# A change to a kernel

A Trainium2 kernel in raw Bass. Each change is traced through the code before it is run; then its result is given, and at the end why.

## The inputs

From the reference program:

~~~python
kernel_name = 'mk_metaformer_d1_conv_nchw1024_d4a4d3'
~~~

The reference program's inputs, by name, type and shape:

~~~text
x: float32 [1, 1024, 64, 64]
L0_conv_log_A: float32 [64]
L0_conv_dt_w: float32 [1, 64]
L0_conv_dt_b: float32 [1]
L0_conv_ln_w: float32 [64, 64]
L0_conv_ln_b: float32 [64, 64]
L0_ffn_in_proj_w: float32 [4096, 1024]
L0_ffn_conv1d_w: float32 [2048, 1, 4]
L0_ffn_conv1d_bias: float32 [2048]
L0_ffn_x_proj_w: float32 [96, 2048]
L0_ffn_dt_proj_w: float32 [2048, 64]
L0_ffn_dt_proj_bias: float32 [2048]
L0_ffn_A_log: float32 [2048, 16]
L0_ffn_D: float32 [2048]
L0_ffn_conv1d_b_w: float32 [2048, 1, 4]
L0_ffn_conv1d_b_bias: float32 [2048]
L0_ffn_x_proj_b_w: float32 [96, 2048]
L0_ffn_dt_proj_b_w: float32 [2048, 64]
L0_ffn_dt_proj_b_bias: float32 [2048]
L0_ffn_A_b_log: float32 [2048, 16]
L0_ffn_D_b: float32 [2048]
L0_ffn_out_proj_w: float32 [1024, 2048]
~~~

## The kernel

This version passes the check below. Parts that the changes do not touch are left out, as marked.

~~~python
from contextlib import ExitStack
import concourse.bass as bass
from concourse import mybir
F32 = mybir.dt.float32
ALU = mybir.AluOpType
ACT = mybir.ActivationFunctionType
P = 128
C = 1024
HW = 4096
ROW = 64
NT = HW // P
KT = C // P
DI = 2048
DB = DI // P
NS = 16
R = 64
XO = R + 2 * NS
T = 512
NCH = HW // T
TB = T // P
TAPS = 4
HALO = TAPS - 1
G = 4
NG = NS // G
NOUT = 6
PN = [2, 5, 8, 11]
VN = [n for n in range(NS) if n not in PN]
NV, NP = len(VN), len(PN)
NW = 4
# ... lines 30 to 35 stand in the diff
    eng.wait_ge(sem, value)
    eng.sem_inc(passed, 1)
class Scope:
    def __init__(self, nc, stage):
        self.nc, self.stage, self.stack, self.sems = nc, stage, ExitStack(), []
    def __enter__(self):
        self.stack.__enter__()
        return self
    def __exit__(self, *a):
        self.stack.__exit__(*a)
        if self.sems:
            self.nc.clear_and_free_semaphores(self.sems)
            self.nc.all_engine_barrier()
    def sb(self, name, shape):
        return self.stack.enter_context(self.nc.sbuf_tensor(f"{self.stage}_{name}", shape, F32))
    def ps(self, name, shape):
        return self.stack.enter_context(self.nc.psum_tensor(f"{self.stage}_{name}", shape, F32))
    def sem(self, name):
        self.sems.append(self.nc.alloc_semaphore(f"{self.stage}_{name}"))
        return self.sems[-1]
    def block(self):
        return self.stack.enter_context(self.nc.Block())
def stage_channel_norm(nc, passed, xn, ident, mean_w, mean_ps, x_d):
    NX = 3
    FULL, LEFT = NT // NX, NT % NX
    with Scope(nc, "n1") as sc:
# ... lines 62 to 122 left out
        def _(dve):
            def statistics(j, i):
# ... lines 125 to 128 left out
                hold(dve, chain, j * (2 * NX) + i * 2 + 1, passed)
                nc.vector.bn_aggr(mv[:, i], stats[:, i].rearrange("p a b -> p (a b)")).then_inc(chain, 1)
                dve.wait_ge(chain, j * (2 * NX) + i * 2 + 2)
                nc.vector.tensor_scalar(mv[:, i, 1:2], mv[:, i, 1:2], EPS_C, None, ALU.add).then_inc(var_ready, 1)
            def normalise(j, i):
# ... lines 134 to 136 left out
                nc.vector.tensor_scalar(xn[:, ds(j * (NX * C) + i * C, C)], xt[:, i], mv[:, i, 0:1],
                                        rstd[:, i:i + 1], ALU.subtract, ALU.mult).then_inc(normalised, 1)
# ... lines 139 to 158 left out
def stage_pixel_variance(nc, xn, mean_w, mean_ps, rstd2):
    with Scope(nc, "n2") as sc:
# ... lines 161 to 170 left out
        def _(dve):
            with dve.Fori(0, NT) as t:
                nc.vector.tensor_tensor(xn[:, ds(t * C, C)], xn[:, ds(t * C, C)], mean_ps[:],
                                        ALU.subtract).then_inc(centred, 1)
            dve.wait_ge(var_done, 1)
            nc.vector.tensor_scalar(rstd2[:], var_ps[:], EPS_HW, None, ALU.add).then_inc(chain, 1)
# ... lines 177 to 204 left out
def stage_channel_scan(nc, passed, xn, ident, rstd2, mv, x_d, lnw_d, lnb_d, dtw_d, dtb_d, loga_d):
    with Scope(nc, "n3") as sc:
        lnw, lnb, aneg = sc.sb("lnw", [P, NT]), sc.sb("lnb", [P, NT]), sc.sb("aneg", [P, NT])
        dtw, dtb, row_w = sc.sb("dtw", [P, 1]), sc.sb("dtb", [P, 1]), sc.sb("row_w", [P, P])
        xin = sc.sb("xin", [P, 2, KT, P])
        mag = sc.sb("mag", [P, 2, C])
# ... lines 211 to 214 left out
        dt_ps = sc.ps("dt_ps", [P, 2, C])
        xt = sc.ps("xt", [P, 2, C])
        par_loaded, x_loaded = sc.sem("par_loaded"), [sc.sem("x_loaded0"), sc.sem("x_loaded1")]
        scaled, normed, dt_done = sc.sem("scaled"), sc.sem("normed"), sc.sem("dt_done")
        ab_done, log_done, relu_done = sc.sem("ab_done"), sc.sem("log_done"), sc.sem("relu_done")
        sp_done, decay_done, scan_done = sc.sem("sp_done"), sc.sem("decay_done"), sc.sem("scan_done")
# ... lines 221 to 225 left out
        def _(sp):
            for dst, src in ((lnw, lnw_d), (lnb, lnb_d), (aneg, loga_d), (dtw, dtw_d), (dtb, dtb_d)):
                sp.dma_start(dst[:], src).then_inc(par_loaded, LOAD)
# ... lines 229 to 240 left out
        def _(dve):
# ... lines 242 to 245 left out
            dve.wait_ge(par_loaded, 5 * LOAD)
# ... lines 247 to 249 left out
            def affine(j):
                for s in range(2):
                    dve.wait_ge(scaled, j * 2 + s + 1)
                    nc.vector.tensor_scalar(xn[:, ds(j * (2 * C) + s * C, C)], xn[:, ds(j * (2 * C) + s * C, C)],
                                            lnw[:, ds(j * 2 + s, 1)], lnb[:, ds(j * 2 + s, 1)],
                                            ALU.mult, ALU.add).then_inc(normed, 1)
            def relu(j):
                for s in range(2):
                    dve.wait_ge(dt_done, j * 2 + s + 1)
                    dve.wait_ge(decay_done, j * 2 + s + 1)
                    nc.vector.tensor_scalar(sp_[:, s], dt_ps[:, s], dtb[:], 0.0, ALU.add,
                                            ALU.max).then_inc(relu_done, 1)
            def add_log(j):
                for s in range(2):
                    dve.wait_ge(log_done, j * 2 + s + 1)
                    dve.wait_ge(relu_done, j * 2 + s + 1)
                    nc.vector.tensor_tensor(sp_[:, s], sp_[:, s], mag[:, s], ALU.add).then_inc(sp_done, 1)
            def scan(j):
                for s in range(2):
                    dve.wait_ge(decay_done, j * 2 + s + 3)
                    dve.wait_ge(added, j * 2 + s + 1)
                    nc.vector.tensor_tensor_scan(scanned[:, s], decay[:, s], xn[:, ds(j * (2 * C) + s * C, C)], 0.0,
                                                 ALU.mult, ALU.add).then_inc(scan_done, 1)
                for s in range(2):
                    dve.wait_ge(scan_done, j * 2 + s + 3)
                    dve.wait_ge(transposed, j * 2 + s + 1)
                    nc.vector.tensor_tensor(xn[:, ds(j * (2 * C) + s * C, C)], scanned[:, s], xt[:, s],
                                            ALU.add).then_inc(added, 1)
                for s in range(2):
                    hold(dve, added, j * 2 + s + 3, passed)
# ... lines 280 to 282 left out
                for s in range(2):
                    hold(dve, chain, j * 6 + s + 1, passed)
# ... lines 285 to 302 left out
        def _(act):
            act.wait_ge(par_loaded, 5 * LOAD)
            nc.scalar.activation(aneg[:], aneg[:], ACT.Exp).then_inc(achain, 1)
            act.wait_ge(achain, 1)
            nc.scalar.mul(aneg[:], aneg[:], -1.0).then_inc(achain, 1)
            act.wait_ge(achain, 2)
            act.sem_inc(decay_done, 2)
            act.sem_inc(scan_done, 2)
            with act.Fori(0, NT // 2) as j:
                for s in range(2):
                    act.wait_ge(relu_done, j * 2 + s + 1)
                    nc.scalar.activation(mag[:, s], dt_ps[:, s], ACT.Abs, bias=dtb[:]).then_inc(ab_done, 1)
                for s in range(2):
                    act.wait_ge(ab_done, j * 4 + s + 1)
                    nc.scalar.activation(mag[:, s], mag[:, s], ACT.Exp, scale=-1.0).then_inc(ab_done, 1)
                for s in range(2):
                    act.wait_ge(ab_done, j * 4 + s + 3)
                    nc.scalar.activation(mag[:, s], mag[:, s], ACT.Ln, bias=1.0).then_inc(log_done, 1)
                for s in range(2):
                    act.wait_ge(par_loaded, 5 * LOAD)
                    act.wait_ge(sp_done, j * 2 + s + 1)
                    act.wait_ge(scan_done, j * 2 + s + 1)
                    nc.scalar.activation(decay[:, s], sp_[:, s], ACT.Exp,
                                         scale=aneg[:, ds(j * 2 + s, 1)]).then_inc(decay_done, 1)
        @block.tensor
        def _(pe):
            def dt_rows(j, ahead):
                for s in range(2):
# ... lines 331 to 333 left out
                    for h in range(2):
                        last = nc.tensor.matmul(dt_ps[:, s, h * 512:(h + 1) * 512], row_w[:],
# ... lines 336 to 351 left out
def stage_token_norm(nc, xn, ident, mv, hnT_d, x1T_d, x_pad_d):
    with Scope(nc, "n4") as sc:
# ... lines 354 to 356 left out
        zero = sc.sb("zero", [P, DB * NS])
# ... lines 358 to 376 left out
        def _(dve):
            dve.sem_inc(x_copied, 2)
            nc.vector.tensor_scalar(rstd[:], mv3[:, :, 1], EPS_T, None, ALU.add).then_inc(chain, 1)
# ... lines 380 to 390 left out
        def _(act):
# ... lines 392 to 394 left out
            with act.Fori(0, NT // 2) as j:
                for s in range(2):
                    act.wait_ge(stats_ready, 1)
                    act.wait_ge(hn_t, j * 2 + s + 1)
                    nc.scalar.activation(hn[:, s], xn[:, ds(j * (2 * C) + s * C, C)], ACT.Identity,
                                         bias=nmr[:, ds(j * 2 + s, 1)],
                                         scale=rstd[:, ds(j * 2 + s, 1)]).then_inc(normed, 1)
                for s in range(2):
                    act.wait_ge(hn_t, j * 2 + s + 3)
                    act.wait_ge(hn_stored[s], (j + 1) * LOAD)
                    nc.scalar.activation(hn_out[:, s], hn_ps[:, s], ACT.Copy).then_inc(hn_copied, 1)
# ... lines 406 to 438 left out
                    sp.dma_start(hn_v[:, :, ds(j * (2 * P) + s * P, P)],
                                 hn_out[:, s].rearrange("p (k t) -> p k t", t=P)).then_inc(hn_stored[s], LOAD)
            sp.wait_ge(zero_stored, 2 * LOAD)
            for s in range(2):
                sp.wait_ge(x_stored[s], (NT // 2 + 1) * LOAD)
                sp.wait_ge(hn_stored[s], (NT // 2 + 1) * LOAD)
def stage_scan(nc, rev, ident, hnT_d, win_d, wx_d, wdt_d, convp_d, par_d, skip_d,
               x_pad_d, xc_d, z_d, bc_d, yT_d):
    name = "bwd" if rev else "fwd"
    first = rev
    with Scope(nc, name) as sc:
        hn = sc.sb("hn", [P, KT, T])
        win = sc.sb("win", [P, 2, KT, P])
        diag = sc.sb("diag", [P, 2, TAPS, P])
        wx = sc.sb("wx", [P, 2, XO])
        convp = sc.sb("convp", [P, 2, TAPS + 1])
        x = sc.sb("x", [P, 2, T + HALO])
        xc_out = sc.sb("xc_out", [P, 2, T])
        z_out = sc.sb("z_out", [P, 2, T])
# ... lines 458 to 468 stand in the diff
        w = sc.sb("w", [P, NW, G, T])
        hc = sc.sb("hc", [P, NOUT, T])
        hs, hp = sc.sb("hs", [P, NP, T]), sc.sb("hp", [P, NP, T])
        y_out = sc.sb("y_out", [P, 2, TB, P])
        da = sc.ps("da", [P, 2, T])
        h = sc.ps("h", [P, 2, T])
        yT = sc.ps("yT", [P, TB, P])
# ... lines 476 to 489 stand in the diff
            return (NCH - 1) * T - k * T if rev else k * T
        def col(k):
            return t0(k) + HALO
        def flip(ap):
            return ap[:, ::-1] if rev else ap
        last_col = 0 if rev else T - 1
        def h_slot(n):
            if n in PN:
                return hs[:, PN.index(n)]
            return h[:, VN.index(n) % 2]
        def state_at(j, s, end, n):
            if end and s == 1:
                return state[:, n:n + 1]
            return state[:, ds(j * (2 * NS) + (s + 1) * NS + n, 1)]
        def state_before(j, s, n):
            return state[:, ds(j * (2 * NS) + s * NS + n, 1)]
        x_at = 0 if rev else HALO
        tap_at = [HALO - k if rev else k for k in range(TAPS)]
        def chunks(eng, pair, between, prologue):
# ... lines 509 to 512 left out
            with eng.Fori(0, NCH - 1) as k:
                with eng.Fori(0, DB // 2 - 1) as j:
                    pair(eng, k * (DB // 2) + j, j, a=True, b=True, k=k)
                pair(eng, k * (DB // 2) + DB // 2 - 1, DB // 2 - 1, a=True, b=True, k=k, end=True)
            with eng.Fori(0, DB // 2 - 1) as j:
                pair(eng, (NCH - 1) * (DB // 2) + j, j, a=False, b=True, k=NCH - 1)
            pair(eng, NCH * (DB // 2) - 1, DB // 2 - 1, a=False, b=True, k=NCH - 1, end=True)
# ... lines 520 to 526 left out
                (False, True): DB * stores[True, False] + DB * (NCH - 1) * stores[True, True]}
        all_stores = base[False, True] + DB * stores[False, True]
        block = sc.block()
        @block.sync
        def _(sp):
            def load_win(s, db):
                sp.dma_start(win[:, s], win_d[ds(db, 1)].rearrange("o p k d -> (o p) k d")).then_inc(win_in[s], LOAD)
            def load_hn(k):
                sp.dma_start(hn[:], hnT_d.rearrange("(k p) t -> p k t", p=P)[:, :, ds(t0(k), T)]
                             ).then_inc(S["hn_loaded"], LOAD)
            def load_a(s, db, k, with_win=True):
                if first and with_win:
                    load_win(s, db)
                if first:
                    halo = x[:, s, T:T + HALO]
                    sp.dma_start(halo, x_pad_d[ds(db * P, P), ds(col(k) + T, HALO)]).then_inc(a_in[s], LOAD)
                else:
                    sp.dma_start(x[:, s], x_pad_d[ds(db * P, P), ds(t0(k), T + HALO)]).then_inc(a_in[s], LOAD)
                sp.dma_start(wx[:, s], wx_d[ds(db, 1)].rearrange("o p k -> (o p) k")).then_inc(a_in[s], LOAD)
# ... lines 546 to 552 stand in the diff
                if not first:
                    load_win(s, db)
            def broadcast(k, ub=None, hn_chunk=None):
                hold(sp, S["proj_copied"], k + 1, S["passed"])
                sp.dma_start(bc_d[ds(k, 1)].rearrange("o n t -> (o n) t"), proj[R:XO, :]).then_inc(S["bc_stored"], LOAD)
                hold(sp, S["bc_stored"], k * LOAD + LOAD, S["passed"])
                for c, g in ((0, 0), (0, 1), (1, 0), (0, 2), (1, 1), (0, 3), (1, 2), (1, 3)):
                    if hn_chunk is not None and (c, g) == (0, 2):
                        load_hn(hn_chunk)
                    if ub is not None and c == 0:
                        hold(sp, S["w_done"], ub * NS + g * G + G, S["passed"])
                    elif ub is not None:
                        in_v, in_p = (sum(n < (g + 1) * G for n in ns) for ns in (VN, PN))
                        hold(sp, S["hc_done"], ub * NV + in_v + 2, S["passed"])
                        hold(sp, S["hp_done"], ub * NP + in_p + NP, S["passed"])
                    dst, sem = ((bcast_b, b_loaded), (bcast_c, c_loaded))[c]
                    src = bc_d[ds(k, 1)][:, c * NS + g * G:c * NS + (g + 1) * G].rearrange("o n t -> (o n) t")
                    sp.dma_start(dst[:, g * G:(g + 1) * G], src.partition_broadcast(P)).then_inc(sem[g], LOAD)
            def pair(eng, m, j, a, b, k=None, end=False, more=True):
                n = stores[a, b]
                ma = a_pair(m, b)
                ka = 0 if not b else k + 1
                start = base[a, b] + (m * (2 * n) if b and a or not b else (m - (NCH - 1) * (DB // 2)) * (2 * n))
                for s in range(2):
                    if not b and first and not end:
                        hold(sp, S["in_mm"], ma * 2 + s + 1, S["passed"])
                        load_win(s, j * 2 + s + 2)
                for s in range(2):
                    db = j * 2 + s
                    ua, ub = ma * 2 + s, m * 2 + s
# ... lines 583 to 589 stand in the diff
                        sp.dma_start(yT_d[ds(ub, 1)].rearrange("o p t d -> (o p) t d"),
                                     y_out[:, 1 - s]).then_inc(S["stored"], LOAD)
                    if a:
                        if first:
                            hold(sp, S["in_copied"], ua + 3, S["passed"])
                            sp.dma_start(x_pad_d[ds(db * P, P), ds(col(ka), T)],
                                         x[:, s, x_at:x_at + T]).then_inc(S["stored"], LOAD)
                    if a and b and end and s == 0 and (more or not first):
                        hold(sp, S["in_mm"], (ua if first else ub) + 2, S["passed"])
                        load_hn(k + 2 if first else k + 1)
                    if a:
                        hold(sp, S["xc_copied"], ua + 3, S["passed"])
                        sp.dma_start(xc_d[ds(ua, 1)].rearrange("o p k -> (o p) k"),
                                     xc_out[:, s]).then_inc(S["stored"], LOAD)
                    if a and b and end and s == 1:
                        broadcast(k + 1, ub)
                    if b:
                        if not first:
                            hold(sp, S["in_copied"], ub + 3, S["passed"])
                            sp.dma_start(z_d[ds(db * P, P), ds(t0(k), T)],
                                         z_out[:, s]).then_inc(S["stored"], LOAD)
                    hold(sp, S["stored"], start * LOAD + (s + 1) * n * LOAD, S["passed"])
                    if a:
                        hold(sp, S["proj_mm"], ua + 1, S["passed"])
                    if b:
                        hold(sp, S["exp_done"], ub * NS + (2 * NS + 1), S["passed"])
                        hold(sp, S["ud_done"], ub + 3, S["passed"])
                    if nxt2 and a and (more or not end):
                        load_a(s, db2, ka + 1 if end else ka)
                    if nxt2:
                        load_b(s, ub + 2, db2)
            def between():
                for s in range(2):
                    load_p(s, s, s)
                for s in range(2):
                    load_b(s, s, s)
# ... lines 626 to 631 stand in the diff
                load_a(s, s, 0)
            with sp.Fori(0, DB // 2 - 1) as j:
                pair(sp, j, j, a=True, b=False)
                for s in range(2):
                    load_a(s, j * 2 + s + 2, 0, with_win=False)
            pair(sp, DB // 2 - 1, DB // 2 - 1, a=True, b=False, end=True)
            between()
            with sp.Fori(0, NCH - 2) as k:
                with sp.Fori(0, DB // 2 - 1) as j:
                    pair(sp, k * (DB // 2) + j, j, a=True, b=True, k=k)
                pair(sp, k * (DB // 2) + DB // 2 - 1, DB // 2 - 1, a=True, b=True, k=k, end=True)
            for k, a in ((NCH - 2, True), (NCH - 1, False)):
                with sp.Fori(0, DB // 2 - 1) as j:
                    pair(sp, k * (DB // 2) + j, j, a=a, b=True, k=k)
                pair(sp, (k + 1) * (DB // 2) - 1, DB // 2 - 1, a=a, b=True, k=k, end=True, more=False)
            hold(sp, S["yT_copied"], NCH * DB + 1, S["passed"])
            sp.dma_start(yT_d[NCH * DB], y_out[:, 1]).then_inc(S["stored"], LOAD)
            hold(sp, S["stored"], all_stores * LOAD + LOAD, S["passed"])
        @block.tensor
        def _(pe):
            def dt_matmul(s, loads):
                pe.wait_ge(p_in[s], loads)
                nc.tensor.matmul(dt_ps[:], wdt[:, s], proj[0:R, :], start=True, stop=True).then_inc(S["dt_mm"], 1)
# ... lines 655 to 662 left out
            def convolution(s, ma, bank=dt_ps[:]):
# ... lines 664 to 678 left out
            def close_projection():
                nc.tensor.matmul(proj_ps[0:XO, :], zero[:, 0:XO], zero[:], start=False,
                                 stop=True).then_inc(S["proj_closed"], 1)
            def pair(eng, m, j, a, b, k=None, end=False):
# ... lines 683 to 694 left out
                for s in range(2):
                    ua, ub = ma * 2 + s, m * 2 + s
                    nxt = a or not (end and s == 1)
                    late = a and end and s == 1
                    hn_loads = (k + 2 if first else k + 1) * LOAD
                    with_in = a or not first
                    own_in = with_in and not (end and s == 1)
                    ahead_in = with_in and end and s == 0
                    for n in range(NS):
# ... lines 704 to 711 left out
                        if nxt and n == (LATE if late else 0):
                            pe.wait_ge(S["dt_read"], ub + 1)
                            if late:
                                pe.wait_ge(S["proj_copied"], k + 2)
# ... lines 716 to 718 left out
                            dt_matmul(1 - s, (m + s) * (NPL * LOAD) + NPL * LOAD)
                            if late:
                                open_projection()
                        if own_in and n in IN_AT:
                            if n == IN_AT[0]:
                                pe.wait_ge(S["in_copied"], (ua if first else ub) + 2)
# ... lines 725 to 727 left out
                        if ahead_in and n in IN2_AT:
                            if n == IN2_AT[0]:
                                pe.wait_ge(S["in_copied"], (ua if first else ub) + 3)
# ... lines 731 to 733 left out
                        if a and n == (0 if late else CONV):
                            if late:
                                pe.wait_ge(S["xc_copied"], ua + 2)
                            else:
                                pe.wait_ge(S["dt_read"], ub + 2)
                            convolution(s, ma)
                        if a and not late and n == PROJ:
                            projection(s, ma)
                        if late and n == LATE - 1:
                            projection(1, ma)
                            close_projection()
                        if n == SKIP:
                            pe.wait_ge(S["ud_done"], ub + 3)
# ... lines 747 to 749 left out
                        if n in VN:
                            i = VN.index(n)
                            pe.wait_ge(S["hc_done"], m * (2 * NV) + s * NV + i + 3)
                            if i == 0:
                                pe.wait_ge(S["yT_copied"], ub + 1)
                            for tb in range(TB):
                                last = nc.tensor.matmul(yT[:, tb], hc[:, (s * NV + i) % NOUT, tb * P:(tb + 1) * P],
                                                        ident[:], is_transpose=True, start=(i == 0 and tb == 0),
                                                        stop=(i == NV - 1 and tb == TB - 1))
                            last.then_inc(S["hc_used"], 1)
            def between():
                close_projection()
                pe.wait_ge(S["proj_copied"], 1)
                dt_matmul(0, NPL * LOAD)
                open_projection()
            def prologue():
                pe.sem_inc(S["hc_used"], NOUT)
                pe.sem_inc(S["hp_used"], NP)
                pe.sem_inc(S["conv_mm"], 2)
                pe.wait_ge(S["setup"], 3)
                open_projection()
            chunks(pe, pair, between, prologue)
# ... lines 772 to 795 stand in the diff
                    act.wait_ge(a_in[s], (ma + 1) * (NA * LOAD))
                    out = x[:, s, x_at:x_at + T]
                else:
                    act.wait_ge(b_in[s], (m + 1) * (NB * LOAD))
                    out = z_out[:, s]
                nc.scalar.activation(out, bank, ACT.Copy).then_inc(S["in_copied"], 1)
            def xc_copy(s, ma, bank=dt_ps[:]):
                act.wait_ge(a_in[s], (ma + 1) * (NA * LOAD))
                act.wait_ge(S["conv_mm"], ma * 2 + s + 3)
                nc.scalar.activation(xc_out[:, s], bank, ACT.Identity,
                                     bias=convp[:, s, TAPS:TAPS + 1]).then_inc(S["xc_copied"], 1)
            def proj_copy(chunk):
                act.wait_ge(S["proj_closed"], chunk + 1)
                nc.scalar.activation(proj[:], proj_ps[0:XO, :], ACT.Copy).then_inc(S["proj_copied"], 1)
            def yT_copy(s, b):
                act.wait_ge(S["hc_used"], b * NV + NOUT)
                nc.scalar.activation(y_out[:, s], yT[:], ACT.Copy).then_inc(S["yT_copied"], 1)
            def diagonal(s, ma):
                act.wait_ge(a_in[s], (ma + 1) * (NA * LOAD))
                act.wait_ge(S["conv_mm"], ma * 2 + s + 1)
                for i in range(TAPS):
                    nc.scalar.activation(diag[:, s, i], ident[:], ACT.Copy,
                                         scale=convp[:, s, i:i + 1]).then_inc(S["diag_done"], 1)
            def save(j, s, end, n):
                if n < 2:
                    nc.scalar.activation(state_before(j, s, NS - 2 + n), h_slot(NS - 2 + n)[:, last_col:last_col + 1],
                                         ACT.Copy).then_inc(S["h_saved"], 1)
                else:
                    nc.scalar.activation(state_at(j, s, end, n - 2), h_slot(n - 2)[:, last_col:last_col + 1],
                                         ACT.Copy).then_inc(S["h_saved"], 1)
            def pair(eng, m, j, a, b, k=None, end=False):
                ma = a_pair(m, b)
                if not b:
                    for s in range(2):
                        diagonal(s, ma)
                        if first:
                            in_copy(s, ma, m, h[:, s])
                    for s in range(2):
                        xc_copy(s, ma, da[:, s])
                    return
                for s in range(2):
# ... lines 837 to 871 stand in the diff
                            xc_copy(s, ma)
                        if a and end and s == 0 and n == 13:
                            diagonal(1, ma)
                        if with_in and end and s == 0 and n == 15:
                            in_copy(1, ma, m)
                        if late and n == 4:
                            xc_copy(1, ma)
                        if late and n == 5:
# ... lines 880 to 892 stand in the diff
                act.sem_inc(S["exp_done"], NS + 1)
# ... lines 894 to 899 stand in the diff
        @block.gpsimd
        def _(pool):
            def clip_v(b):
                hold(pool, S["dt_read"], b + 1, S["passed"])
                nc.gpsimd.tensor_scalar(v[:], dt[:], 1.0, 1e-5, ALU.min, ALU.max).then_inc(S["v_done"], 1)
# ... lines 905 to 916 stand in the diff
                pool.wait_ge(b_loaded[g], chunk * LOAD + LOAD)
                pool.wait_ge(S["scan_done"], b * NS + (g * G + G - NW * G + SCR))
                if single:
                    for i in range(G):
                        nc.gpsimd.tensor_tensor(w[:, g, i], du[:, s], bcast_b[:, g * G + i],
                                                ALU.mult).then_inc(S["w_done"], 1)
                else:
                    nc.gpsimd.tensor_tensor(w[:, g], du[:, s].unsqueeze(1).to_broadcast([P, G, T]),
                                            bcast_b[:, g * G:(g + 1) * G], ALU.mult).then_inc(S["w_done"], G)
            def weigh_c(b, i, chunk):
                n = PN[i]
                pool.wait_ge(c_loaded[n // G], chunk * LOAD + LOAD)
                pool.wait_ge(S["scan_done"], b * NS + (n + 1 + SCR))
                pool.wait_ge(S["hp_used"], b * NP + i + 1)
                nc.gpsimd.tensor_tensor(hp[:, i], hs[:, i], bcast_c[:, n], ALU.mult).then_inc(S["hp_done"], 1)
            def pair(eng, m, j, a, b, k=None, end=False):
                if not b:
                    return
                for s in range(2):
                    ub = m * 2 + s
                    nxt = a or not (end and s == 1)
                    late = a and end and s == 1
                    k2 = k + 1 if late else k
                    p_loads = (m + s) * (NPL * LOAD) + NPL * LOAD
                    weigh_b(s, ub, 2, k)
                    if nxt and not late:
                        clip_v(ub + 1)
                    weigh_c(ub, 0, k)
                    weigh_b(s, ub, 3, k)
                    if late:
                        clip_v(ub + 1)
                    weigh_c(ub, 1, k)
                    if late or not nxt:
                        weigh_c(ub, 2, k)
                    if nxt:
                        scan_input(1 - s, ub + 1, p_loads)
                        if not late:
                            weigh_c(ub, 2, k)
                        weigh_b(1 - s, ub + 1, 0, k2, single=late)
                    weigh_c(ub, 3, k)
                    if nxt:
                        weigh_b(1 - s, ub + 1, 1, k2)
            def between():
                clip_v(0)
                scan_input(0, 0, NPL * LOAD)
# ... lines 962 to 969 left out
        def _(dve):
            def slot_free(b, n):
                if n in PN:
                    dve.wait_ge(S["hp_done"], b * NP + (PN.index(n) + 1))
                else:
                    dve.wait_ge(S["hc_done"], b * NV + VN.index(n) + 1)
            def pair(eng, m, j, a, b, k=None, end=False):
                ma = a_pair(m, b)
                for s in range(2):
                    if not b:
                        continue
                    def scan(n):
                        p = s * NS + n
                        dve.wait_ge(S["exp_done"], m * 32 + (p + 1 + NS + 1))
                        if n < G or n % G == 0:
                            dve.wait_ge(S["w_done"], m * 32 + (s * 16 + (n + 1 if n < G else n + G)))
                        slot_free(m * 2 + s, n)
                        nc.vector.tensor_tensor_scan(flip(h_slot(n)), flip(da[:, n % 2]),
                                                     flip(w[:, n // G, n % G]),
                                                     state_at(j, s, end, n), ALU.mult,
                                                     ALU.add).then_inc(S["scan_done"], 1)
                    def weigh(n):
                        p, i = s * NS + n, s * NV + VN.index(n)
                        dve.wait_ge(c_loaded[n // G], k * LOAD + LOAD)
                        dve.wait_ge(S["scan_done"], m * 32 + p + 1 + SCR)
                        dve.wait_ge(S["hc_used"], m * (2 * NV) + i + 1)
                        if a or not end or s == 0 or n < NS - 2:
                            dve.wait_ge(S["h_saved"], m * (2 * NS) + (s * NS + n + 3))
                        nc.vector.tensor_tensor(hc[:, i % NOUT], h_slot(n), bcast_c[:, n],
                                                ALU.mult).then_inc(S["hc_done"], 1)
                    for n in range(NS):
                        scan(n)
                        if n in PN:
                            weigh(n - 2)
                            weigh(n - 1)
                        if n in (NS - 3, NS - 1):
                            weigh(n - 1)
                            weigh(n)
            def between():
                dve.wait_ge(S["setup"], 3)
                dve.wait_ge(S["proj_copied"], 1)
                nc.vector.memset(h[:], 0.0).then_inc(S["setup"], 1)
            def prologue():
# ... lines 1013 to 1018 stand in the diff
        wout = sc.sb("wout", [P, KT, DB, P])
        yg = sc.sb("yg", [P, 2, DB, T])
        yf, yb = sc.sb("yf", [P, 2, T]), sc.sb("yb", [P, 2, T])
        z, sz = sc.sb("z", [P, 2, T]), sc.sb("sz", [P, 2, T])
        x1 = sc.sb("x1", [P, 2, T])
        o, test = sc.sb("o", [P, 2, T]), sc.sb("test", [P, 2, T])
        zero, one, minus = sc.sb("zero", [P, T]), sc.sb("one", [P, T]), sc.sb("minus", [P, T])
        yt_ps, o_ps = sc.ps("yt_ps", [P, 2, T]), sc.ps("o_ps", [P, 2, T])
        w_loaded, const_ready = sc.sem("w_loaded"), sc.sem("const_ready")
        y_loaded, x_loaded = [sc.sem(f"y_loaded{s}") for s in range(2)], [sc.sem(f"x_loaded{s}") for s in range(2)]
        o_stored = [sc.sem(f"o_stored{s}") for s in range(2)]
        summed, silu_done, yt_done, gated = sc.sem("summed"), sc.sem("silu_done"), sc.sem("yt_done"), sc.sem("gated")
        o_mm, o_read, o_step, o_done = sc.sem("o_mm"), sc.sem("o_read"), sc.sem("o_step"), sc.sem("o_done")
        STEPS = 6
        block = sc.block()
        def chunks(eng, prepare, project, ahead=0):
            def step(c, g, q):
                q2 = q + ahead
                if q2 < KT:
                    prepare(c + 1, 1 - g, q2)
                elif not (isinstance(c, int) and c + 2 == NCH):
# ... lines 1040 to 1054 left out
        def _(sp):
            sp.sem_inc(o_stored[0], LOAD)
            sp.sem_inc(o_stored[1], LOAD)
            def prepare(c, g, q):
                for s in range(2):
                    db = 2 * q + s
                    hold(sp, gated, c * DB + db + 1, passed)
                    sp.dma_start(yf[:, s], yf_d[ds(c * DB + db + 1, 1)].rearrange("o p t d -> (o p) (t d)")
                                 ).then_inc(y_loaded[s], LOAD)
                    sp.dma_start(yb[:, s], yb_d[ds((NCH - 1) * DB + db + 1 - c * DB, 1)]
                                 .rearrange("o p t d -> (o p) (t d)")).then_inc(y_loaded[s], LOAD)
                    sp.dma_start(z[:, s], z_d[db * P:(db + 1) * P, ds(c * T, T)]).then_inc(y_loaded[s], LOAD)
                if isinstance(c, int) and c == 0:
                    sp.dma_start(wout[:, q], wout_d[q]).then_inc(w_loaded, LOAD)
            def project(c, g, q):
                s = q % 2
                hold(sp, o_done, c * KT + q + 1, passed)
                sp.dma_start(x1[:, s], x1T_d[q * P:(q + 1) * P, ds(c * T, T)]).then_inc(x_loaded[s], LOAD)
                hold(sp, o_done, c * KT + q + 3, passed)
# ... lines 1074 to 1078 left out
        def _(pool):
# ... lines 1080 to 1082 left out
            def prepare(c, g, q):
                for s in range(2):
                    pool.wait_ge(y_loaded[s], c * (KT * 3 * LOAD) + (q + 1) * 3 * LOAD)
                    nc.gpsimd.tensor_tensor(yf[:, s], yf[:, s], yb[:, s], ALU.add).then_inc(summed, 1)
# ... lines 1087 to 1116 left out
        def _(dve):
# ... lines 1118 to 1127 left out
            def project(c, g, q):
                s = q % 2
                def after(step):
                    hold(dve, o_step, c * (KT * STEPS) + (q * STEPS + step), passed)
# ... lines 1132 to 1146 left out
                nc.vector.tensor_tensor(o[:, s], o[:, s], x1[:, s], ALU.add).then_inc(o_done, 1)
            chunks(dve, prepare, project)
def metaformer(nc, x, dt_w, dt_b, log_a, ln_w, ln_b, winx, winz, wout, wx, wdt, convp, par, skip, out):
# ... lines 1150 to 1153 left out
    xc = scratch("xc", (NCH * DB, P, T))
    bc = scratch("bc", (NCH, 2 * NS, T))
    yT = [scratch(f"yT{d}", (NCH * DB + 1, P, TB, P)) for d in range(2)]
    with Scope(nc, "all") as top:
        ident = top.sb("ident", [P, P])
        passed = top.sem("passed")
        with Scope(nc, "norm") as sc:
# ... lines 1161 to 1164 left out
            with Scope(nc, "mean") as ms:
                mean_ps = ms.ps("mean_ps", [P, C])
                stage_channel_norm(nc, passed, xn, ident, mean_w, mean_ps, x)
                stage_pixel_variance(nc, xn, mean_w, mean_ps, rstd2)
            stage_channel_scan(nc, passed, xn, ident, rstd2, mv, x, ln_w, ln_b, dt_w, dt_b, log_a)
            stage_token_norm(nc, xn, ident, mv, hnT, x1T, x_pad)
        for rev in (True, False):
            d = int(rev)
            stage_scan(nc, rev, ident, hnT, winx if rev else winz, wx[d], wdt[d], convp[d], par[d], skip[d], x_pad, xc, z, bc,
                       yT[d])
        stage_out(nc, passed, ident, yT[0], yT[1], z, wout, x1T, out)
def kernel(**inputs):
# ... lines 1177 to 1196 left out
    for d, b in enumerate(("", "b_")):
        arrays[f"wx{d}"] = g[f"L0_ffn_x_proj_{b}w"].T.reshape(DB, P, XO)
        arrays[f"wdt{d}"] = g[f"L0_ffn_dt_proj_{b}w"].reshape(DB, P, R).transpose(0, 2, 1)
        arrays[f"convp{d}"] = per_block(g[f"L0_ffn_conv1d_{b}w"], g[f"L0_ffn_conv1d_{b}bias"])
        arrays[f"par{d}"] = per_block(g[f"L0_ffn_dt_proj_{b}bias"], g["L0_ffn_A_b_log" if d else "L0_ffn_A_log"])
        arrays[f"skip{d}"] = per_block(g["L0_ffn_D_b" if d else "L0_ffn_D"])
# ... lines 1203 to 1206 left out
    both = {n: [ap[f"{n}0"], ap[f"{n}1"]] for n in ("wx", "wdt", "convp", "par", "skip")}
    metaformer(nc, ap["x"], ap["dt_w"], ap["dt_b"], ap["log_a"], ap["ln_w"], ap["ln_b"], ap["winx"], ap["winz"],
               ap["wout"], both["wx"], both["wdt"], both["convp"], both["par"], both["skip"], out)
    r = run_bass_kernel_spmd(nc, [arrays], core_ids=[0])
    return r.results[0]["out"].reshape(1, C, 64, 64)
~~~

## The check

Each version is built for the chip and then run in the instruction-level simulator with its race detector on. The run must end, and the outputs must be finite and agree with the reference within bounds. A version can fail by a data race, a semaphore race, a deadlock, NaN or inf, wrong values, a read of memory that it has not written, or a refusal by the build. The simulator fills memory that was never written with NaN and refuses most reads of bytes that still belong to an earlier tile.

## Change 1, to the kernel above

~~~diff
--- before.py
+++ after.py
@@ -30,6 +30,8 @@
 EPS_C, EPS_HW, EPS_T = 1e-6, 1e-5, 1e-5
 FMAX = 3.4028234663852886e38
 LOAD = 16
+NPAR = NS + 4
+BIAS, BIAS_HIGH, BIAS_LOW, ONE = range(NS, NPAR)
 def ds(start, n):
     return bass.ds(start, n)
 def hold(eng, sem, value, passed):
@@ -458,11 +460,11 @@
         zero = sc.sb("zero", [P, T])
         proj = sc.sb("proj", [XO, T])
         bcast_b, bcast_c = sc.sb("bcast_b", [P, NS, T]), sc.sb("bcast_c", [P, NS, T])
-        par, skip = sc.sb("par", [P, 2, 1 + NS]), sc.sb("skip", [P, 2, 1])
+        par, skip = sc.sb("par", [P, DB, 1 + NS]), sc.sb("skip", [P, 2, 1])
+        prm, unit_prm = sc.sb("prm", [P, DB * NPAR]), sc.sb("unit_prm", [P, 2, NPAR])
         wdt = sc.sb("wdt", [R, 2, P])
         xc = sc.sb("xc", [P, 2, T])
         state = sc.sb("state", [P, DB * NS])
-        aneg = sc.sb("aneg", [P, 2, NS])
         v, dt = sc.sb("v", [P, T]), sc.sb("dt", [P, T])
         mag = sc.sb("mag", [P, T])
         delta, u, du, ud = (sc.sb(n, [P, 2, T]) for n in ("delta", "u", "du", "ud"))
@@ -476,14 +478,14 @@
         proj_ps = sc.ps("proj_ps", [P, T])
         dt_ps, in_ps = sc.ps("dt_ps", [P, T]), sc.ps("in_ps", [P, T])
         names = ("setup", "hn_loaded", "diag_done", "in_mm", "in_copied", "conv_mm", "xc_copied", "proj_mm",
-                 "proj_closed", "proj_copied", "bc_stored", "dt_mm", "dt_read", "v_done", "abs_done", "mag_done", "ln_done", "relu_done",
-                 "aneg_step", "pre_step", "du_done", "ud_done", "exp_done", "w_done", "scan_done", "hc_done", "h_saved",
+                 "proj_closed", "proj_copied", "bc_stored", "dt_mm", "dt_read", "v_done", "mag_done", "ln_done", "delta_done",
+                 "par_loaded", "prm_step", "unit_prm_done", "u_done", "du_done", "ud_done", "exp_done", "w_done", "scan_done", "hc_done", "h_saved",
                  "hc_used", "hp_done", "hp_used", "yT_copied", "stored", "passed")
         S = {n: sc.sem(n) for n in names}
         b_loaded, c_loaded = [sc.sem(f"b_loaded{g}") for g in range(NG)], [sc.sem(f"c_loaded{g}") for g in range(NG)]
         a_in, p_in, b_in, win_in = ([sc.sem(f"{n}{s}") for s in range(2)] for n in ("a_in", "p_in", "b_in", "win_in"))
         NA = 3
-        NPL = 3
+        NPL = 2
         NB = 1
         SCR = 4 * NW - 3
         def t0(k):
@@ -546,7 +548,6 @@
                 sp.dma_start(convp[:, s], convp_d[ds(db, 1)].rearrange("o p k -> (o p) k")).then_inc(a_in[s], LOAD)
             def load_p(s, u_, db):
                 sp.dma_start(wdt[:, s], wdt_d[ds(db, 1)].rearrange("o p k -> (o p) k")).then_inc(p_in[s], LOAD)
-                sp.dma_start(par[:, s], par_d[ds(db, 1)].rearrange("o p k -> (o p) k")).then_inc(p_in[s], LOAD)
                 sp.dma_start(xc[:, s], xc_d[ds(u_, 1)].rearrange("o p k -> (o p) k")).then_inc(p_in[s], LOAD)
             def load_b(s, u_, db):
                 sp.dma_start(skip[:, s], skip_d[ds(db, 1)].rearrange("o p k -> (o p) k")).then_inc(b_in[s], LOAD)
@@ -583,7 +584,7 @@
                     db2 = s if end else db + 2
                     nxt2 = b and (a or not end)
                     if nxt2:
-                        hold(sp, S["pre_step"], ub * 2 + 2, S["passed"])
+                        hold(sp, S["du_done"], ub + 1, S["passed"])
                         load_p(s, ub + 2, db2)
                     if b:
                         hold(sp, S["yT_copied"], ub + 1, S["passed"])
@@ -626,6 +627,7 @@
                 broadcast(0, hn_chunk=1 if first else 0)
                 for s in range(2):
                     load_a(s, s, 1)
+            sp.dma_start(par[:], par_d.rearrange("u p k -> p u k")).then_inc(S["par_loaded"], LOAD)
             if first:
                 load_hn(0)
             for s in range(2):
@@ -772,24 +774,27 @@
             close_projection()
         @block.scalar
         def _(act):
+            def load_prm(s, db):
+                nc.scalar.activation(unit_prm[:, s], prm[:, ds(db * NPAR, NPAR)], ACT.Copy
+                                     ).then_inc(S["unit_prm_done"], 1)
             def dt_read(s, b_p1):
+                act.wait_ge(S["unit_prm_done"], b_p1)
                 act.wait_ge(S["dt_mm"], b_p1)
-                nc.scalar.activation(dt[:], dt_ps[:], ACT.Identity, bias=par[:, s, 0:1]).then_inc(S["dt_read"], 1)
-            def abs_step(s, b_p1):
+                nc.scalar.activation(dt[:], dt_ps[:], ACT.Identity, bias=unit_prm[:, s, BIAS:BIAS + 1]
+                                     ).then_inc(S["dt_read"], 1)
+            def exp_step(s, b_p1):
                 act.wait_ge(S["v_done"], b_p1)
-                nc.scalar.activation(mag[:], v[:], ACT.Abs, bias=par[:, s, 0:1]).then_inc(S["abs_done"], 1)
-            def exp_step(s, b_p1):
-                nc.scalar.activation(aneg[:, s], par[:, s, 1:1 + NS], ACT.Exp).then_inc(S["aneg_step"], 1)
-                act.wait_ge(S["abs_done"], b_p1)
-                nc.scalar.activation(mag[:], mag[:], ACT.Exp, scale=-1.0).then_inc(S["mag_done"], 1)
-                act.wait_ge(S["aneg_step"], b_p1 * 2 - 1)
-                nc.scalar.mul(aneg[:, s], aneg[:, s], -1.0).then_inc(S["aneg_step"], 1)
-            def ln_step(b_p1):
+                nc.scalar.activation(mag[:], v[:], ACT.Exp, bias=unit_prm[:, s, BIAS_LOW:BIAS_LOW + 1]
+                                     ).then_inc(S["mag_done"], 1)
+            def ln_step(s, b_p1):
                 act.wait_ge(S["mag_done"], b_p1)
-                nc.scalar.activation(mag[:], mag[:], ACT.Ln, bias=1.0).then_inc(S["ln_done"], 1)
-            def relu_step(s, b_p1):
-                act.wait_ge(S["abs_done"], b_p1)
-                nc.scalar.activation(v[:], v[:], ACT.Relu, bias=par[:, s, 0:1]).then_inc(S["relu_done"], 1)
+                nc.scalar.activation(mag[:], mag[:], ACT.Ln, bias=unit_prm[:, s, ONE:ONE + 1]).then_inc(S["ln_done"], 1)
+            def delta_step(s, b_p1):
+                act.wait_ge(S["ln_done"], b_p1)
+                if not isinstance(b_p1, int):
+                    act.wait_ge(S["du_done"], b_p1 - 1)
+                nc.scalar.activation(delta[:, s], mag[:], ACT.Identity, bias=unit_prm[:, s, BIAS_HIGH:BIAS_HIGH + 1]
+                                     ).then_inc(S["delta_done"], 1)
             def in_copy(s, ma, m, bank=in_ps[:]):
                 act.wait_ge(S["in_mm"], (ma if first else m) * 2 + s + 1)
                 if first:
@@ -837,35 +842,34 @@
                     nxt = a or not (end and s == 1)
                     late = a and end and s == 1
                     with_in = a or not first
-                    p_loads, b_p1 = (m + s) * (NPL * LOAD) + NPL * LOAD, m * 2 + s + 2
-                    read_at, abs_at, exp_at, ln_at, relu_at, ud_at = (7, 8, 10, 10, 10, 11) if late else (4, 5, 7, 8, 5, 10)
+                    b_p1 = m * 2 + s + 2
+                    read_at, exp_at, ln_at, delta_at, ud_at = (7, 8, 10, 10, 11) if late else (4, 5, 7, 8, 10)
                     for n in range(NS):
                         act.wait_ge(S["scan_done"], m * 32 + (s * 16 + n - 1 + SCR))
                         save(j, s, end, n)
                         if n == 0:
-                            act.wait_ge(S["pre_step"], m * 4 + s * 2 + 2)
-                            act.wait_ge(S["aneg_step"], m * 4 + s * 2 + 2)
+                            act.wait_ge(S["delta_done"], m * 2 + s + 1)
                             act.wait_ge(b_in[s], (m + 1) * (NB * LOAD))
                         nc.scalar.activation(da[:, n % 2], delta[:, s], ACT.Exp,
-                                             scale=aneg[:, s, n:n + 1]).then_inc(S["exp_done"], 1)
+                                             scale=unit_prm[:, s, n:n + 1]).then_inc(S["exp_done"], 1)
                         if a and n == 1 and not late:
                             diagonal(s, ma)
                         if n == 2:
                             yT_copy(1 - s, m * 2 + s)
+                        if nxt and n == 3:
+                            load_prm(1 - s, 0 if end and s == 1 else j * 2 + s + 1)
                         if nxt and n == read_at:
-                            act.wait_ge(p_in[1 - s], p_loads)
                             dt_read(1 - s, b_p1)
-                        if nxt and n == abs_at:
-                            abs_step(1 - s, b_p1)
-                        if nxt and n == relu_at:
-                            relu_step(1 - s, b_p1)
                         if nxt and n == exp_at:
                             exp_step(1 - s, b_p1)
                         if with_in and not (end and s == 1) and n == 7:
                             in_copy(s, ma, m)
                         if nxt and n == ln_at:
-                            ln_step(b_p1)
+                            ln_step(1 - s, b_p1)
+                        if nxt and n == delta_at:
+                            delta_step(1 - s, b_p1)
                         if n == ud_at:
+                            act.wait_ge(S["u_done"], m * 2 + s + 1)
                             nc.scalar.activation(ud[:, s], u[:, s], ACT.Copy,
                                                  scale=skip[:, s]).then_inc(S["ud_done"], 1)
                         if a and not late and n == 10:
@@ -880,13 +884,12 @@
                             proj_copy(k + 1)
             def between():
                 proj_copy(0)
-                act.wait_ge(p_in[0], NPL * LOAD)
                 act.wait_ge(S["setup"], 4)
+                load_prm(0, 0)
                 dt_read(0, 1)
-                abs_step(0, 1)
                 exp_step(0, 1)
-                ln_step(1)
-                relu_step(0, 1)
+                ln_step(0, 1)
+                delta_step(0, 1)
             def prologue():
                 act.sem_inc(S["in_copied"], 2)
                 act.sem_inc(S["xc_copied"], 2)
@@ -894,6 +897,16 @@
                 act.sem_inc(S["ud_done"], 2)
                 nc.scalar.preload_act_table_set("natural_log_exp_and_others")
                 act.wait_ge(S["setup"], 3)
+                prm_v = prm[:].rearrange("p (u k) -> p u k", k=NPAR)
+                act.wait_ge(S["par_loaded"], LOAD)
+                nc.scalar.activation(prm_v[:, :, 0:NS], par[:, :, 1:1 + NS], ACT.Exp).then_inc(S["prm_step"], 1)
+                nc.scalar.activation(prm_v[:, :, BIAS], par[:, :, 0], ACT.Copy).then_inc(S["prm_step"], 1)
+                nc.scalar.activation(prm_v[:, :, BIAS_HIGH], par[:, :, 0], ACT.Relu).then_inc(S["prm_step"], 1)
+                act.wait_ge(S["prm_step"], 3)
+                nc.scalar.mul(prm_v[:, :, 0:NS], prm_v[:, :, 0:NS], -1.0).then_inc(S["prm_step"], 1)
+                nc.scalar.activation(prm_v[:, :, ONE], prm_v[:, :, BIAS_HIGH], ACT.Exp, scale=-1.0
+                                     ).then_inc(S["prm_step"], 1)
+                act.wait_ge(S["prm_step"], 6)
             chunks(act, pair, between, prologue)
             act.wait_ge(S["stored"], all_stores * LOAD)
             yT_copy(1, NCH * DB)
@@ -905,12 +918,9 @@
             def scan_input(s, b, p_loads):
                 pool.wait_ge(p_in[s], p_loads)
                 hold(pool, S["ud_done"], b + 1, S["passed"])
-                nc.gpsimd.tensor_scalar(u[:, s], xc[:, s], 10.0, -10.0, ALU.min, ALU.max).then_inc(S["pre_step"], 1)
-                pool.wait_ge(S["ln_done"], b + 1)
-                pool.wait_ge(S["relu_done"], b + 1)
-                pool.wait_ge(S["exp_done"], b * NS + 1)
-                nc.gpsimd.tensor_tensor(delta[:, s], v[:], mag[:], ALU.add).then_inc(S["pre_step"], 1)
-                pool.wait_ge(S["pre_step"], b * 2 + 2)
+                nc.gpsimd.tensor_scalar(u[:, s], xc[:, s], 10.0, -10.0, ALU.min, ALU.max).then_inc(S["u_done"], 1)
+                pool.wait_ge(S["u_done"], b + 1)
+                pool.wait_ge(S["delta_done"], b + 1)
                 nc.gpsimd.tensor_tensor(du[:, s], delta[:, s], u[:, s], ALU.mult).then_inc(S["du_done"], 1)
             def weigh_b(s, b, g, chunk, single=False):
                 pool.wait_ge(S["du_done"], b + 1)
@@ -1013,6 +1023,10 @@
                 dve.sem_inc(S["scan_done"], SCR)
                 dve.sem_inc(S["hc_done"], 2)
                 nc.vector.memset(yT[:], 0.0).then_inc(S["setup"], 1)
+                prm_v = prm[:].rearrange("p (u k) -> p u k", k=NPAR)
+                dve.wait_ge(S["prm_step"], 3)
+                nc.vector.tensor_tensor(prm_v[:, :, BIAS_LOW], prm_v[:, :, BIAS], prm_v[:, :, BIAS_HIGH],
+                                        ALU.subtract).then_inc(S["prm_step"], 1)
             chunks(dve, pair, between, prologue)
 def stage_out(nc, passed, ident, yf_d, yb_d, z_d, wout_d, x1T_d, out_d):
     with Scope(nc, "out") as sc:
~~~

### Trace

1. The diff, in order.
 - Constants: `NPAR = NS + 4` = 20; `BIAS, BIAS_HIGH, BIAS_LOW, ONE` = 16, 17, 18, 19.
 - SBUF: `par` grows to [P, 16, 17]; `prm` [P, 320] and `unit_prm` [P, 2, 20] are new; `aneg` goes.
 - Semaphores: `abs_done`, `relu_done`, `aneg_step`, `pre_step` go; `delta_done`, `par_loaded`, `prm_step`, `unit_prm_done`, `u_done` come; `NPL` 3 to 2.
 - SP: the `par` load leaves `load_p`; one whole load at the start; the hold before `load_p` is now on `du_done`.
 - ACT: `load_prm` copies per-unit columns; softplus is rewritten; `delta` is written here; the prologue fills `prm`.
 - Pool: `scan_input` loses the add into `delta` and its waits.
 - DVE: the prologue subtracts into `BIAS_LOW`.

2. Values. Old delta is softplus(v+b), from |v+b|, exp, ln and relu. New: `mag` = exp(v + LOW), LOW = b − relu(b) = min(b,0); ln(mag + ONE), ONE = exp(−relu(b)); plus HIGH = max(b,0). The sum is ln(e^(v+b) + 1), the same function. v lies in [1e-5, 1], so `mag` ≤ e. For large b, ONE tends to 0 while mag ≥ 1; for very negative b, ONE = 1. The Ln argument is always positive, and no overflow appears.

3. Prologue ordering. SP issues the `par` load first, giving `par_loaded` 16, and ACT waits for it. ACT writes 0:NS, BIAS, HIGH (`prm_step` 3) and waits 3 before the in-place `mul` and before `ONE` reads HIGH. DVE also waits 3 before reading BIAS and HIGH. Could another increment meet the wait for 3? The two later ACT increments and the DVE one all sit behind that same wait, so only the first three count. Then 3 + 2 + 1 = 6, and ACT waits 6 before any `load_prm`. ACT's `setup` wait needs no DVE work behind the new DVE wait: `memset(yT[:]...)` precedes it. All twenty columns of each unit are written: 0–15, BIAS, HIGH, LOW, ONE.

4. Operand legality. The load's destination is `par[:]`, partitions in dim 0; the source is a DRAM rearrangement with runs of 17 floats, 2,048 runs over 16 engines, far below the descriptor limit. Strided `[:, :, BIAS]` views are plain element steps in a partition. DVE's two SBUF inputs both start at partition 0. Scales and biases are [P,1] fp32 columns. Relu and Copy need a table entry: the Trainium skill's page on ScalarE activation LUTs says cheap functions such as relu and copy are in every set, and the preloaded set holds exp and ln.

5. Space. Bytes per partition: hn 16384, win 8192, diag 4096, wx 768, convp 40, x 4120, xc_out and z_out 8192, zero and proj 4096, both bcasts 65536, skip 8, wdt 1024, xc 4096, state 1024, v and dt 4096, mag 2048, delta/u/du/ud 16384, w 32768, hc 12288, hs and hp 16384, y_out 4096, ident 512: 206,152. New par 1088, prm 1280, unit_prm 160 give 208,680. The Trainium skill's SBUF page gives about 208 KiB usable. It fits with about 4,100 to spare, unless padding is far larger than these sizes suggest.

6. `unit_prm` counts. `between` makes `unit_prm_done` 1 and `dt_read(0, 1)` waits 1. During unit ub, the load at n == 3 makes it ub+2, which is `b_p1`. The index: j=0, s=0 loads block 1; j=0, s=1 loads 2; j=7, s=0 loads 15; j=7, s=1 loads 0. The last unit 127 has `nxt` false and loads nothing. Correct blocks.

7. Does `load_prm(1 - s, ...)` overwrite columns that the exps of unit ub−1 still read? At n=3 ACT has waited `scan_done` for 16·ub + 2 real scans (SCR = 13 is pre-added). Those scans waited for exps of unit ub, hence for all sixteen of ub−1 in the count. Closed by `act.wait_ge(S["scan_done"], ...)`.

8. `delta[:, 1-s]` is now overwritten at n=8 (10 when late). Its readers are the exps of ub−1, closed as in step 7, and Pool's `du` of ub−1. The wait is `du_done` ≥ b_p1 − 1 = ub+1, covering ub as well. With no pre-increment, middle unit 50 waits 51, and `du` of unit 50 was made during unit 49. The guard `isinstance(b_p1, int)` is suspicious: the final pair has m = 63, so s=0 gives integer 128 and skips the wait. Is unit 125's `du` ordered there? ACT has already waited for scans of unit 126; DVE's scan waited `w_done` for 126; Pool's `weigh_b` for 126 waited `du_done` 127. That chain orders it.

9. `mag`, `v`, `dt`. `exp_step` of ub+1 overwrites `mag`; its last reader, `delta_step` of ub, is covered by the n == 0 wait on `delta_done` ub+1. `clip_v(ub+1)` overwrites `v` after `dt_read` ub+2, itself issued after that wait, so the old `exp_step` has finished. `dt_read` overwrites `dt` after ACT saw the earlier `v_done` in `exp_step`. The removed relu reader of `v` leaves nothing open.

10. Pool removals. The old `exp_done` wait protected `delta` from Pool's write; Pool no longer writes it. `du` is written after `u_done` b+1 and `delta_done` b+1. Old `du[:, 1-s]` readers: `weigh_b(s, ub, 3)` waited for all scans of ub−1, which needed its last `w_done`. `u` is rewritten after `ud_done` b+1, meaning ud of b−2 with 2 pre-added. ACT's `ud` of unit ub now has its own `u_done` wait, m*2+s+1 = ub+1.

11. Loads. With NPL = 2, slot 1 of unit 2m+1 has m+1 loads: 32m + 32, matching `(m + s) * 32 + 32` at s=0; at s=1, slot 0 has m+2 loads: 32(m+1) + 32. SP's `du_done` ub+1 implies `xc` was read (u before du), and `wdt` was read (delta after dt_read after dt_mm), so refilling is ordered.

12. Is there a cycle? Non-late: read 4, exp 5, ln 7, delta 8. Pool clips after `weigh_b(…, 2)`, then waits for delta before the next unit's group 0; ACT's n ≤ 8 work needs only this unit's w, and its group 3 precedes `scan_input`. Late: clip follows `weigh_c(ub, 0)`, which needs scan 2, available before ACT n=8; `weigh_c(ub, 2)` needs scan 8, whose exp precedes ACT n=10. No cycle appears. Omitted PE lines cannot be checked for removed semaphore names; the printed uses are consistent.

13. Weighing. No fault is found. The riskiest new access is ACT's write of `delta` beside Pool's `du` read, closed by `act.wait_ge(S["du_done"], b_p1 - 1)` and, in the final pair, by the `w_done` and `scan_done` chain. The forecast is that the version passes.

Verdict before the run: it passes the check (chance of passing: 86 in 100).

### Result

The version passed the check.

## Why change 1 passed

A near version deadlocked:

~~~text
DeadlockException: Deadlock detected!
simulate(): machine quiescent with 10 timeline(s) still parked — deadlock:
  Core 0: ACT waits for DVE, DVE waits for ACT.
  The program has branches, so an instruction said to be still to come may never run.
  Core 0: ACT is stuck at I-3583 (EventSemaphore, just before kernel.py:901): bwd_setup (Sem101) is 2 and must be >= 3. DVE I-5592 (Memset, kernel.py:1028) would add 1, but comes 2 instructions after I-5590, where DVE is stuck; 1 more instruction would add to it.
[cut]
~~~

From that version to this one:

~~~diff
--- before.py
+++ after.py
@@ -792,5 +792,6 @@
             def delta_step(s, b_p1):
                 act.wait_ge(S["ln_done"], b_p1)
-                act.wait_ge(S["du_done"], b_p1 - 1)
+                if not isinstance(b_p1, int):
+                    act.wait_ge(S["du_done"], b_p1 - 1)
                 nc.scalar.activation(delta[:, s], mag[:], ACT.Identity, bias=unit_prm[:, s, BIAS_HIGH:BIAS_HIGH + 1]
                                      ).then_inc(S["delta_done"], 1)
@@ -1021,10 +1022,10 @@
             def prologue():
                 dve.sem_inc(S["scan_done"], SCR)
+                dve.sem_inc(S["hc_done"], 2)
+                nc.vector.memset(yT[:], 0.0).then_inc(S["setup"], 1)
                 prm_v = prm[:].rearrange("p (u k) -> p u k", k=NPAR)
                 dve.wait_ge(S["prm_step"], 3)
                 nc.vector.tensor_tensor(prm_v[:, :, BIAS_LOW], prm_v[:, :, BIAS], prm_v[:, :, BIAS_HIGH],
                                         ALU.subtract).then_inc(S["prm_step"], 1)
-                dve.sem_inc(S["hc_done"], 2)
-                nc.vector.memset(yT[:], 0.0).then_inc(S["setup"], 1)
             chunks(dve, pair, between, prologue)
 def stage_out(nc, passed, ident, yf_d, yb_d, z_d, wout_d, x1T_d, out_d):
~~~

The easiest place to break is the DVE prologue, where the new subtract into `BIAS_LOW` must wait for ACT. ACT begins its `prm` work only after `act.wait_ge(S["setup"], 3)`. One of those three increments comes from DVE: `nc.vector.memset(yT[:], 0.0).then_inc(S["setup"], 1)`. In the passing version this memset is issued before `dve.wait_ge(S["prm_step"], 3)`. DVE therefore owes that `setup` wait nothing when it parks, and ACT can make the three `prm_step` increments.

In the near version the memset stands after that wait and the subtract. The message shows the circle: ACT is stuck with `bwd_setup` at 2, needing 3, and DVE I-5592 (Memset) would add 1 but comes 2 instructions after I-5590, where DVE is stuck. The printed part does not name the semaphore at I-5590; it is likely the `prm_step` wait, the only wait printed in that prologue.

The rule comes from the code and the message: an engine's increment placed behind its own wait cannot help satisfy that wait. The rest then holds as `prm_step` counts 3, then 3 + 2 + 1 = 6, before ACT leaves its prologue.

The trace in hindsight. The forecast was right. Step 3 decided it: "`memset(yT[:]...)` precedes it" is the very order that the near version reverses. The SBUF sum recounts to 208,680 bytes against about 208 KiB, a margin of about 4,100; the `p_in` values 32m + 32 and 32(m+1) + 32 also recount.

The pass settles, for the simulator, step 5's reservation about padding and step 12's "Omitted PE lines cannot be checked for removed semaphore names", the one step that named left-out lines. Step 8's chain for unit 125, through `w_done` and `du_done` 127, holds in the printed code. A run on a chip is not run.

To carry over. When a wait on another engine is added to a prologue, list what that engine itself waits for first, and check that every increment this engine owes it is issued ahead of the new wait.
